# A change to a kernel

A Trainium2 kernel in raw Bass. Each change is traced through the code before it is run; then its result is given, and at the end why.

## The inputs

From the reference program:

~~~python
kernel_name = 'mk_audio_tower_d1_tok_audfeat512_r4_7a560d'
~~~

The reference program's inputs, by name, type and shape:

~~~text
x: float32 [8, 750, 128]
L0_tok_W: float32 [128, 640]
L0_tok_b: float32 [128]
L0_tok_gamma: float32 [128]
L0_tok_beta: float32 [128]
L0_attn_Wq: float32 [128, 128]
L0_attn_bq: float32 [128]
L0_attn_Wk: float32 [128, 128]
L0_attn_bk: float32 [128]
L0_ffn_pos_w: float32 [128, 1, 3]
L0_ffn_pos_b: float32 [128]
L0_ffn_qkv_w: float32 [384, 128]
L0_ffn_qkv_b: float32 [384]
L0_ffn_wo_w: float32 [128, 128]
L0_ffn_wo_b: float32 [128]
~~~

## The kernel

This version passes the check below. Parts that the changes do not touch are left out, as marked.

~~~python
from contextlib import ExitStack
import concourse.bass as bass
from concourse import mybir
P = 128
F32 = mybir.dt.float32
BF16 = mybir.dt.bfloat16
ALU = mybir.AluOpType
ACT = mybir.ActivationFunctionType
AX = mybir.AxisListType
S_AT = (15, 18, 21, 24, 27, 30)
P_AT = tuple(j + 4 for j in S_AT)
A_AT = tuple(j + 5 for j in S_AT)
FRONT = {(8, "G"): "h_rows0", (9, "F"): "h_rows1", (12, "F"): "xn_cols0", (12, "G"): "xn_cols1",
         (13, "F"): "q0", (13, "G"): "q1", (14, "F"): "k0", (14, "G"): "k1"}
for _t in range(6):
    FRONT |= {(S_AT[_t], "F"): f"S0.{_t}", (S_AT[_t], "G"): f"S1.{_t}",
              (P_AT[_t], "F"): f"P0.{_t}", (P_AT[_t], "G"): f"P1.{_t}", (A_AT[_t], "F"): f"A0.{_t}"}
Y_AT = A_AT[-1] + 1
FRONT |= {(Y_AT + 2, "F"): "y_cols0", (Y_AT + 2, "G"): "y_cols1", (Y_AT + 4, "F"): "qh0", (Y_AT + 4, "G"): "qh1",
          (Y_AT + 5, "F"): "kh0", (Y_AT + 5, "G"): "kh1", (Y_AT + 6, "F"): "v0", (Y_AT + 6, "G"): "v1"}
END = {(53, "F"): "o_cols0", (53, "G"): "o_cols1", (54, "F"): "out0", (54, "G"): "out1"}
FRONT_NO = {name: n for n, (_, name) in enumerate(sorted(FRONT.items()))}
END_NO = {name: n for n, (_, name) in enumerate(sorted(END.items()))}
FIRST, LAST_PERIOD = 8, 56
def audio_tower_kernel(nc: bass.Bass, x, tok_W, tok_b, tok_gamma, tok_beta, attn_Wq, attn_bq, attn_Wk, attn_bk,
                       pos_w, pos_b, qkv_w, qkv_b, wo_w, wo_b, out):
    B, T, C = x.shape
    TAPS = tok_W.shape[1] // C
    N = T - TAPS + 1
    H2 = N // 2
    NT = -(-N // P)
    NP = NT * P
    LAST = N - (NT - 1) * P
    XR = T // NT
    HEADS = 8
    D = C // HEADS
    DA = D + 1
    SCALE = float(C) ** -0.5
    EPS = 1e-5
    WEIGHT_LOADS = 16
    TPB = HEADS * NT
    BIG = float(2.0 ** 80)
    assert N == 2 * H2 and XR * NT == T and C == P and H2 <= 512 and NT == 6 and B % 2 == 0
    PAIRS = ((0, 0), (0, 1), (0, 2), (1, 0), (1, 1), (2, 0))
    RQ = len(PAIRS) * D
    NF, NE = len(FRONT), len(END)
    qk_parts = nc.dram_tensor("qk_parts", [B, 2, 3, C, NP], BF16, kind="Internal").ap()
    def front_no(fb, name):
        n = FRONT_NO[name]
        return n if isinstance(fb, int) and fb == 0 else (NF + NE) * fb - NE + n
    def end_no(b, name):
        before = 0 if isinstance(b, int) and b == B - 1 else NF
        return (NF + NE) * (b + 1) - NE + before + END_NO[name]
    with ExitStack() as ctx:
        def sb(name, shape, dt=F32):
            return ctx.enter_context(nc.sbuf_tensor(name, shape, dt))
        def sem(name):
            return ctx.enter_context(nc.semaphore(name))
        pair = [ctx.enter_context(nc.psum_tensor(f"pair{i}", [P, 2, 512], F32)) for i in range(4)]
        ident = sb("ident", [P, P])
        ident_bf = sb("ident_bf", [P, P], BF16)
# ... lines 62 to 92 left out
        h2 = sb("h2", [P, NT, P])
# ... lines 94 to 103 left out
        neg_max = sb("neg_max", [P, 1])
        prob = sb("prob", [P, NP])
        row_sum = sb("row_sum", [P, 1])
        row_inv = sb("row_inv", [P, 1])
        probT = sb("probT", [P, NT, P])
        att = sb("att", [P, P])
        yn = sb("yn", [P, NT, P])
# ... lines 111 to 115 left out
        rem = sb("rem", [P, 2, N])
        parts = sb("parts", [P, 2, 3, NP], BF16)
        v_rows = sb("v_rows", [P, NT, P])
        v_aug = sb("v_aug", [P, NT, HEADS, DA])
        stack = sb("stack", [P, 2, 2, NP], BF16)
        v_head = sb("v_head", [P, 2, NT, DA])
        top_a = sb("top_a", [P, 2, 8])
        top_b = sb("top_b", [P, 2, 8])
        rest = sb("rest", [P, 2, H2])
        shift = sb("shift", [P, 2, RQ + 1], BF16)
        pen = sb("pen", [P, 2, NP], BF16)
        wT = sb("wT", [P, 2, 2, 3 * P])
        o_raw = sb("o_raw", [P, B, NT, HEADS * DA])
# ... lines 129 to 135 left out
        s_mem = sem("memsets_done")
# ... lines 137 to 149 left out
        s_full = sem("job_done")
        s_drain = sem("job_copied_out")
# ... lines 152 to 158 left out
        s_yn = sem("yn_ready")
        s_nmax = sem("attn_max")
        s_prob = sem("attn_probs")
        s_rinv = sem("attn_inverse")
# ... lines 163 to 172 left out
        s_seen = sem("parts_seen")
        s_v = sem("values_ready")
        s_stack = [sem(f"stack{u}_loaded") for u in range(2)]
        s_vh = sem("v_head_ready")
        s_sc = sem("scores_ready")
        s_ta = sem("top_a_found")
        s_rest = sem("rest_ready")
        s_tb = sem("top_b_found")
        s_shift = sem("shift_ready")
        s_ones = sem("row_of_ones")
        s_row = sem("shift_row")
        s_rowc = sem("shift_row_in_stack")
        s_pen = sem("penalty_ready")
        s_st = sem("masked_scoresT")
        s_wT = sem("weightsT_ready")
        s_pv = sem("head_output")
        s_o = sem("o_raw_ready")
# ... lines 190 to 193 left out
        def halves(ap):
            return ap.rearrange("p (h n) -> p h n", h=2)
        def copied(eng, number):
            eng.wait_ge(s_drain, number + 1)
        def periods(eng_period, eng):
            for j in range(FIRST, TPB):
                eng_period(-1, j, front=0)
            for j in range(FIRST):
                eng_period(0, j, front=None)
            with eng.Fori(0, B - 1) as b:
                for j in range(FIRST, LAST_PERIOD):
                    eng_period(b, j, front=b + 1)
            for j in range(FIRST, LAST_PERIOD):
                eng_period(B - 1, j, front=None)
        def begun(b):
            return not (isinstance(b, int) and b < 0)
        def steps(b, j, lag):
            i = j - lag
            if isinstance(b, int) and (b < 0 or (b == 0 and i < 0) or (b == B - 1 and i >= TPB)):
                return None, None
            return i, b * TPB + i
        def job_bank(front, number):
            if isinstance(front, int):
                return pair[number // 2 % 2][:, number % 2, :], 4
            return pair[3][:, 0, :], 1
        def apart(ins):
            return ins.wait_op(s_id0, 2, "sem-ge")
        block = ctx.enter_context(nc.Block())
        @block.sync
# ... lines 223 to 290 left out
        def _(pool):
# ... lines 292 to 299 left out
            nc.gpsimd.affine_select(out=ident_bf[:], in_=ident_bf[:], compare_op=ALU.not_equal, fill=1.0,
                                    base=0, pattern=[[-1, P]], channel_multiplier=1).then_inc(s_id, 1)
            nc.gpsimd.memset(shift[:], 0.0).then_inc(s_mem, 1)
            nc.gpsimd.memset(real[:], 1.0).then_inc(s_mem, 1)
            nc.gpsimd.memset(neg_half[:], -0.5).then_inc(s_mem, 1)
            nc.gpsimd.memset(hb[:, N:NP], 0.0).then_inc(s_mem, 1)
            nc.gpsimd.memset(qT[:, N:NP], 0.0).then_inc(s_mem, 1)
            nc.gpsimd.memset(prob[:, N:NP], 0.0).then_inc(s_mem, 1)
            nc.gpsimd.memset(yT[:, 0:1], 0.0).then_inc(s_mem, 1)
            nc.gpsimd.memset(y2T[:, N:NP], 0.0).then_inc(s_mem, 1)
            nc.gpsimd.memset(parts[:, :, :, N:NP], 0.0).then_inc(s_mem, 1)
            nc.gpsimd.memset(pen[:, :, N:NP], 1.0).then_inc(s_mem, 1)
            nc.gpsimd.memset(v_aug[:, :, :, D:DA], 1.0).then_inc(s_mem, 1)
            pool.wait_ge(s_mem, 11)
            nc.gpsimd.affine_select(out=real[:], in_=real[:], compare_op=ALU.is_ge, fill=0.0, base=N - 1,
                                    pattern=[[-P, NT]], channel_multiplier=-1).then_inc(s_mem, 1)
            pool.wait_ge(s_w, 16 * WEIGHT_LOADS)
            nc.gpsimd.tensor_scalar(bq_s[:], vec[:, 3:4], SCALE, None, ALU.mult).then_inc(s_small, 1)
            nc.gpsimd.tensor_scalar(q2b_s[:], qkvb[:, 0, :], SCALE, None, ALU.mult).then_inc(s_small, 1)
            nc.gpsimd.tensor_scalar(posw1[:], posw[:, 1:2], 1.0, None, ALU.add).then_inc(s_small, 1)
            pool.wait_ge(s_bagg, 2)
            nc.gpsimd.tensor_tensor(tok_rstd[:], tok_ve[:], neg_half[:, 0:1], ALU.pow).then_inc(s_bpow, 1)
            pool.wait_ge(s_mem, 12)
            pool.wait_ge(s_small, 3)
            def front_ops(j, fb):
                for ln, at in ((0, 10), (1, Y_AT)):
                    if j == at:
                        pool.wait_ge(s_lmv, NT * (2 * fb + ln + 1))
                        apart(nc.gpsimd.tensor_scalar(ln_ve[:], ln_mv[:, :, 1], EPS, None, ALU.add)).then_inc(s_lve, 1)
                        pool.wait_ge(s_lve, 2 * fb + ln + 1)
                        nc.gpsimd.tensor_tensor(ln_pow[:], ln_ve[:], neg_half[:], ALU.pow).then_inc(s_lpow, 1)
                        pool.wait_ge(s_lpow, 2 * fb + ln + 1)
                        nc.gpsimd.tensor_tensor(ln_rstd[:], ln_pow[:], real[:], ALU.mult).then_inc(s_lrs, 1)
                if j in A_AT:
                    t = A_AT.index(j)
                    copied(pool, front_no(fb, f"A0.{t}"))
                    nc.gpsimd.tensor_tensor(h2[:, t, :], att[:], h1[:, t, :], ALU.add).then_inc(s_h2, 1)
                if j == Y_AT + 1:
                    pool.wait_ge(s_h2, NT * fb + NT)
                    for t in range(NT):
                        nc.gpsimd.tensor_tensor(hT[:, fb, P * t:P * (t + 1)], h2[:, t, :], wob_row[:], ALU.add
                                                ).then_inc(s_resid, 1)
                for w, name, at in ((0, "qh1", Y_AT + 5), (1, "kh1", Y_AT + 6)):
                    if j == at:
                        copied(pool, front_no(fb, name))
                        nc.gpsimd.tensor_tensor(rem[:, w, :], qf[:, w, :], parts[:, w, 0, 0:N], ALU.subtract
                                                ).then_inc(s_rem, 1)
                    if j == at + 1:
                        pool.wait_ge(s_rem, 2 * fb + w + 1)
                        pool.wait_ge(s_p2, 2 * fb + w + 1)
                        nc.gpsimd.tensor_tensor(parts[:, w, 2, 0:N], rem[:, w, :], parts[:, w, 1, 0:N], ALU.subtract
                                                ).then_inc(s_p3, 1)
                if j in (Y_AT + 8, Y_AT + 9):
                    f = j - Y_AT - 8
                    copied(pool, front_no(fb, "v1"))
                    if f == 0 and not isinstance(fb, int):
                        pool.wait_ge(s_vh, HEADS * fb)
                    for t in range(3 * f, 3 * f + 3):
                        nc.gpsimd.tensor_tensor(v_aug[:, t, :, 0:D], v_rows[:, t, :].rearrange("p (h d) -> p h d", d=D),
                                                vb_row[:].rearrange("p (h d) -> p h d", d=D), ALU.add).then_inc(s_v, 1)
            def period(b, j, front):
                i, n = steps(b, j, 1)
                if i is not None:
                    s = i % 2
                    if i % NT == 0:
                        u = (i // NT) % 2
                        if i % TPB == 0:
                            pool.wait_ge(s_v, NT * (b + i // TPB + 1))
                        if not (isinstance(b, int) and b == 0 and i < 2 * NT):
                            pool.wait_ge(s_pv, n - NT)
                        apart(nc.gpsimd.tensor_copy(v_head[:, u, :, :], v_aug[:, :, (i // NT) % HEADS, :])
                              ).then_inc(s_vh, 1)
                    pool.wait_ge(s_ta, n + 1)
                    if not (isinstance(b, int) and b == 0 and i < 2):
                        pool.wait_ge(s_row, n - 1)
                    apart(nc.gpsimd.tensor_scalar(shift[:, s, RQ:RQ + 1], top_a[:, s, 0:1], -1.0, None, ALU.mult)
                          ).then_inc(s_shift, 1)
                if front is not None:
                    front_ops(j, front)
                if begun(b) and j in (55,):
                    copied(pool, end_no(b, "out1"))
                    pool.wait_ge(s_out, 32 * b + 16)
                    for f in range(2):
                        nc.gpsimd.tensor_tensor(res[:, 3 * f:3 * f + 3, :].rearrange("p t c -> p (t c)"),
                                                proj[:, 3 * f:3 * f + 3, :].rearrange("p t c -> p (t c)"),
                                                hT[:, b, 3 * P * f:3 * P * (f + 1)], ALU.add).then_inc(s_res, 1)
            periods(period, pool)
        @block.tensor
        def _(pe):
            def mm(o, l, r, start=True, stop=True):
                return nc.tensor.matmul(o, lhsT=l, rhs=r, start=start, stop=stop, skip_group_check=True)
# ... lines 391 to 399 left out
            def tok(p, first):
                for u in range(2):
                    pe.wait_ge(s_xin[u], 16 * (p + 1))
                    if not first:
                        pe.wait_ge(s_xT, 2 * p + u - 1)
                    for t in range(NT):
                        last = nc.tensor.transpose(pair[u][:, t // 3, XR * (t % 3):XR * (t % 3 + 1)],
                                                   x_sb[0:XR, u, t, :], ident[0:XR, 0:XR])
                    last.then_inc(s_xps, 1)
                for u in range(2):
                    pe.wait_ge(s_xT, 2 * p + u + 1)
                    if not first:
                        pe.wait_ge(s_h, 2 * p + u - 1)
                    for f in range(2):
                        for c in range(TAPS):
                            last = mm(pair[2 + u][:, f, 0:H2], W_cols[:, c, :], xT[:, u, H2 * f + c:H2 * f + c + H2],
                                      c == 0, c == TAPS - 1)
                    last.then_inc(s_conv, 1)
            tok(0, True)
            with pe.Fori(1, B // 2) as p:
                tok(p, False)
            pe.wait_ge(s_xT, B)
            pe.wait_ge(s_h, B)
            obank = pair[3][:, 1, 0:DA]
            def turn(bank, blocks, src):
                for n, t in enumerate(blocks):
                    last = nc.tensor.transpose(bank[:, P * n:P * (n + 1)], src(t), ident[:])
                return last
            HALF = (range(0, 4), range(4, NT))
            def job(b, j, slot, front):
                if front is not None and (j, slot) in FRONT:
                    name, fb = FRONT[j, slot], front
                    number = front_no(fb, name)
                elif begun(b) and (j, slot) in END:
                    name, fb = END[j, slot], b
                    number = end_no(b, name)
                else:
                    return
                kind = name.split(".")[0][:-1]
                bank, in_turn = job_bank(front, number)
                if in_turn == 1 or name in ("q0", "S0.0") or kind == "A":
                    pe.wait_ge(s_drain, number)
                elif number >= in_turn:
                    pe.wait_ge(s_drain, number - in_turn + 1)
                half = int(name.split(".")[0][-1])
                t = int(name.split(".")[1]) if "." in name else None
                tokens = slice(H2 * half, H2 * (half + 1))
                if kind == "h_rows":
                    pe.wait_ge(s_hb, fb + 1)
                    last = turn(bank, HALF[half], lambda t: hb[:, P * t:P * (t + 1)])
                elif kind == "xn_cols":
                    pe.wait_ge(s_xn, fb + 1)
                    last = turn(bank, HALF[half], lambda t: xn[:, t, :])
                elif kind == "q":
                    last = mm(bank[:, 0:H2], Wq_sb[:], xnT[:, tokens])
                elif kind == "k":
                    last = mm(bank[:, 0:H2], Wk_sb[:], xnT[:, tokens])
                elif kind == "S":
                    last = mm(bank[:, 0:H2], qT[:, P * t:P * (t + 1)], kT[:, tokens])
                elif kind == "P":
                    pe.wait_ge(s_prob, NT * fb + t + 1)
                    last = turn(bank, HALF[half], lambda j: prob[:, P * j:P * (j + 1)])
                elif kind == "A":
                    for k in range(NT):
                        last = mm(bank[:, 0:P], probT[:, k, :], xn[:, k, :], k == 0, k == NT - 1)
                elif kind == "y_cols":
                    pe.wait_ge(s_yn, fb + 1)
                    last = turn(bank, HALF[half], lambda t: yn[:, t, :])
                elif kind in ("qh", "kh"):
                    pe.wait_ge(s_y2, fb + 1)
                    last = mm(bank[:, 0:H2], qkv_cols[:, ("qh", "kh").index(kind), :], y2T[:, tokens])
                elif kind == "v":
                    for n, k in enumerate(HALF[half]):
                        last = mm(bank[:, P * n:P * (n + 1)], y2T[:, P * k:P * (k + 1)], qkv_cols[:, 2, :])
                elif kind == "o_cols":
                    pe.wait_ge(s_on, fb + 1)
                    last = turn(bank, HALF[half], lambda t: o_n[:, t, :, :].rearrange("p h d -> p (h d)"))
                elif kind == "out":
                    for n, k in enumerate(HALF[half]):
                        last = mm(bank[:, P * n:P * (n + 1)], oT[:, P * k:P * (k + 1)], wo_cols[:])
                last.then_inc(s_full, 1)
            def period(b, j, front):
# ... lines 482 to 497 left out
                if i is not None:
                    s, u = i % 2, (i // NT) % 2
                    pe.wait_ge(s_rowc, n + 1)
                    pe.wait_ge(s_pen, n + 1)
                    if not (isinstance(b, int) and b == 0 and i < 1):
                        pe.wait_ge(s_wT, n)
                    for f in range(2):
                        o = pair[2][:, f, :]
                        for k in range(3):
# ... lines 507 to 509 left out
                               True, False)
                            last = mm(dst, pen[:, s, keys], neg_big[:], False, True)
                    last.then_inc(s_st, 1)
                job(b, j, "G", front)
                i, n = steps(b, j, 3)
                if i is not None and not (isinstance(b, int) and b == 0 and i < 1):
                    pe.wait_ge(s_o, n)
                i, n = steps(b, j, 1)
                if i is not None:
                    pe.wait_ge(s_shift, n + 1)
                    if not (isinstance(b, int) and b == 0 and i < 1):
                        pe.wait_ge(s_rowc, n)
                    mm(pair[3][0:RQ + 1, 1, P:2 * P], shift[:, i % 2, :], ident_bf[:]).then_inc(s_row, 1)
                i, n = steps(b, j, 3)
                if i is not None:
                    s, u = i % 2, (i // NT) % 2
                    if i % NT == 0:
                        pe.wait_ge(s_vh, b * HEADS + i // NT + 1)
                    pe.wait_ge(s_wT, n + 1)
                    for k in range(NT):
                        last = mm(obank, wT[:, s, k // 3, P * (k % 3):P * (k % 3 + 1)], v_head[:, u, k, :],
                                  k == 0, k == NT - 1)
                    last.then_inc(s_pv, 1)
            periods(period, pe)
        @block.scalar
        def _(act):
            act.wait_ge(s_wt, 2)
            nc.scalar.activation(W_cols[:, 0:3, :], pair[0][:, 0, 0:3 * P], ACT.Copy).then_inc(s_wc, 1)
            nc.scalar.activation(W_cols[:, 3:TAPS, :], pair[0][:, 1, 0:(TAPS - 3) * P], ACT.Copy).then_inc(s_wc, 1)
            nc.scalar.activation(qkv_cols[:], pair[1][:, 0, 0:3 * P], ACT.Copy).then_inc(s_wc, 1)
            nc.scalar.activation(wo_cols[:], pair[1][:, 1, 0:P], ACT.Copy).then_inc(s_wc, 1)
            def tok(p, first):
                for u in range(2):
                    act.wait_ge(s_xps, 2 * p + u + 1)
                    if not first:
                        act.wait_ge(s_conv, 2 * p + u - 1)
                    nc.scalar.activation(halves(xT[:, u, :]), pair[u][:, :, 0:T // 2], ACT.Copy).then_inc(s_xT, 1)
                for u in range(2):
                    act.wait_ge(s_conv, 2 * p + u + 1)
                    nc.scalar.activation(halves(hT[:, 2 * p + u, 0:N]), pair[2 + u][:, :, 0:H2], ACT.Relu,
                                         bias=vec[:, 0:1]).then_inc(s_h, 1)
            tok(0, True)
            with act.Fori(1, B // 2) as p:
                tok(p, False)
            act.wait_ge(s_bn, 1)
            act.wait_ge(s_small, 3)
            act.wait_ge(s_mem, 12)
            def copy_out(b, j, slot, front):
                if front is not None and (j, slot) in FRONT:
                    name, fb = FRONT[j, slot], front
                    number = front_no(fb, name)
                elif begun(b) and (j, slot) in END:
                    name, fb = END[j, slot], b
                    number = end_no(b, name)
                else:
                    return
                act.wait_ge(s_full, number + 1)
                bank, _ = job_bank(front, number)
                kind = name.split(".")[0][:-1]
                half = int(name.split(".")[0][-1])
                t = int(name.split(".")[1]) if "." in name else None
                tokens = slice(H2 * half, H2 * (half + 1))
                tiles = slice(4 * half, min(4 * half + 4, NT))
                width = P * (4, 2)[half]
                at = 4 * P * half
                wide, product = bank[:, 0:width], bank[:, 0:H2]
                if kind == "h_rows":
                    ins = nc.scalar.activation(h1[:, tiles, :], wide, ACT.Copy)
                elif kind == "xn_cols":
                    ins = nc.scalar.activation(xnT[:, at:at + width], wide, ACT.Copy)
                elif kind == "q":
                    ins = nc.scalar.activation(qT[:, tokens], product, ACT.Identity, bias=bq_s[:], scale=SCALE)
                elif kind == "k":
                    ins = nc.scalar.activation(kT[:, tokens], product, ACT.Identity, bias=vec[:, 4:5])
                elif kind == "S":
                    if half == 0 and not (isinstance(fb, int) and t == 0):
                        act.wait_ge(s_prob, NT * fb + t)
                    ins = nc.scalar.activation(att_sc[:, tokens], product, ACT.Copy)
                elif kind == "P":
                    ins = nc.scalar.activation(probT[:, tiles, :], wide, ACT.Copy)
                elif kind == "A":
                    act.wait_ge(s_rinv, NT * fb + t + 1)
                    if not (isinstance(fb, int) and t == 0):
                        act.wait_ge(s_h2, NT * fb + t)
                    ins = nc.scalar.activation(att[:], bank[:, 0:P], ACT.Copy, scale=row_inv[:])
                elif kind == "y_cols":
                    ins = nc.scalar.activation(yT[:, 1 + at:1 + at + width], wide, ACT.Copy)
                elif kind == "qh":
                    if half == 0 and not isinstance(fb, int):
                        act.wait_ge(s_stored, 96 * fb)
                    nc.scalar.activation(parts[:, 0, 0, tokens], product, ACT.Identity, bias=q2b_s[:], scale=SCALE
                                         ).then_inc(s_p1, 1)
                    ins = nc.scalar.activation(qf[:, 0, tokens], product, ACT.Identity, bias=q2b_s[:], scale=SCALE)
                elif kind == "kh":
                    nc.scalar.activation(parts[:, 1, 0, tokens], product, ACT.Identity, bias=qkvb[:, 1, :]
                                         ).then_inc(s_p1, 1)
                    ins = nc.scalar.activation(qf[:, 1, tokens], product, ACT.Identity, bias=qkvb[:, 1, :])
                elif kind == "v":
                    ins = nc.scalar.activation(v_rows[:, tiles, :], wide, ACT.Copy)
                elif kind == "o_cols":
                    ins = nc.scalar.activation(oT[:, at:at + width], wide, ACT.Copy)
                elif kind == "out":
                    ins = nc.scalar.activation(proj[:, tiles, :], wide, ACT.Copy)
                ins.then_inc(s_drain, 1)
            def period(b, j, front):
                if front is not None and j == FIRST:
                    nc.scalar.activation(hb[:, 0:N], hT[:, front, 0:N], ACT.Identity, bias=bn_bias[:],
                                         scale=bn_scale[:]).then_inc(s_hb, 1)
                i, n = steps(b, j, 4)
                if i is not None:
                    h = (i // NT) % HEADS
                    act.wait_ge(s_pv, n + 1)
                    nc.scalar.activation(o_raw[:, b + i // TPB, i % NT, DA * h:DA * (h + 1)],
                                         pair[3][:, 1, 0:DA], ACT.Copy).then_inc(s_o, 1)
                i, n = steps(b, j, 2)
                if i is not None:
                    act.wait_ge(s_row, n + 1)
                    nc.scalar.activation(stack[RQ:RQ + 1, (i // NT) % 2, 0, P * (i % NT):P * (i % NT + 1)],
                                         pair[3][RQ:RQ + 1, 1, P:2 * P], ACT.Copy).then_inc(s_rowc, 1)
                i, n = steps(b, j, 2)
                if i is not None:
                    s = i % 2
                    act.wait_ge(s_tb, n + 1)
                    if not (isinstance(b, int) and b == 0 and i < 2):
                        act.wait_ge(s_st, n - 1)
                    nc.scalar.activation(halves(pen[:, s, 0:N]), pair[s][:, :, 0:H2], ACT.Relu,
                                         bias=top_b[:, s, 7:8], scale=-1.0).then_inc(s_pen, 1)
                i, n = steps(b, j, 3)
                if i is not None:
                    act.wait_ge(s_st, n + 1)
                    if not (isinstance(b, int) and b == 0 and i < 2):
                        act.wait_ge(s_pv, n - 1)
                    nc.scalar.activation(wT[:, i % 2], pair[2][:, :, 0:3 * P], ACT.Exp).then_inc(s_wT, 1)
                copy_out(b, j, "F", front)
                copy_out(b, j, "G", front)
                if front is not None and j - 2 in S_AT:
                    t = S_AT.index(j - 2)
                    act.wait_ge(s_nmax, NT * front + t + 1)
                    nc.scalar.activation(prob[:, 0:N], att_sc[:], ACT.Exp, bias=neg_max[:],
                                         accum_out=row_sum[:]).then_inc(s_prob, 1)
                if front is not None and j == Y_AT + 2:
                    copied(act, front_no(front, "y_cols1"))
                    nc.scalar.activation(y2a[:], yT[:, 1:N + 1], ACT.Identity, bias=vec[:, 5:6],
                                         scale=posw1[:]).then_inc(s_y2a, 1)
            periods(period, act)
        @block.vector
        def _(dve):
            nc.vector.memset(stack[RQ:RQ + 1, :, 1, :], 1.0).then_inc(s_ones, 1)
            with dve.Fori(0, B // 2) as p:
                for u in range(2):
# ... lines 660 to 665 left out
            dve.wait_ge(s_bagg, 1)
            nc.vector.tensor_scalar(tok_ve[:], tok_mv[:, 1:2], EPS, None, ALU.add).then_inc(s_bagg, 1)
            dve.wait_ge(s_bpow, 1)
            dve.wait_ge(s_w, 16 * WEIGHT_LOADS)
            nc.vector.tensor_tensor(bn_scale[:], tok_rstd[:], vec[:, 1:2], ALU.mult).then_inc(s_bagg, 1)
            dve.wait_ge(s_bagg, 3)
            nc.vector.tensor_tensor(bn_tmp[:], tok_mv[:, 0:1], bn_scale[:], ALU.mult).then_inc(s_bagg, 1)
            dve.wait_ge(s_bagg, 4)
            nc.vector.tensor_tensor(bn_bias[:], vec[:, 2:3], bn_tmp[:], ALU.subtract).then_inc(s_bn, 1)
            dve.wait_ge(s_small, 3)
            def front_ops(j, slot, fb):
                at = j, slot
                for ln, src, dst, stats_at, mv_at, out_at, done in (
                        (0, h1, xn, {(9, "b"): (0, 1, 2), (10, "a"): (3, 4, 5)}, {(10, "b"): range(NT)}, 11, s_xn),
                        (1, h2, yn, {(A_AT[t] + 1, "a"): (t,) for t in range(NT)},
                         {(A_AT[t] + 1, "b"): (t,) for t in range(NT)}, Y_AT + 1, s_yn)):
                    for t in stats_at.get(at, ()):
                        if ln == 0:
                            if t in (0, 3):
                                copied(dve, front_no(fb, f"h_rows{t // 3}"))
                        else:
                            dve.wait_ge(s_h2, NT * fb + t + 1)
                        nc.vector.bn_stats(ln_stats[:, t, :], src[:, t, :]).then_inc(s_lst, 1)
                    for t in mv_at.get(at, ()):
                        dve.wait_ge(s_lst, NT * (2 * fb + ln) + t + 1)
                        apart(nc.vector.bn_aggr(ln_mv[:, t, :], ln_stats[:, t, :])).then_inc(s_lmv, 1)
                    if j == out_at:
                        if slot == "a":
# ... lines 694 to 697 left out
                                                           ln_rstd[:, t:t + 1], ALU.subtract, ALU.mult)
                        if slot == "b":
                            last.then_inc(done, 1)
                if slot == "a" and j - 1 in S_AT:
                    t = S_AT.index(j - 1)
                    copied(dve, front_no(fb, f"S1.{t}"))
                    nc.vector.tensor_reduce(neg_max[:], att_sc[:], AX.X, ALU.max, negate=True).then_inc(s_nmax, 1)
                if slot == "a" and j - 3 in S_AT:
                    t = S_AT.index(j - 3)
                    dve.wait_ge(s_prob, NT * fb + t + 1)
                    nc.vector.reciprocal(row_inv[:], row_sum[:]).then_inc(s_rinv, 1)
                if at == (Y_AT + 3, "a"):
                    dve.wait_ge(s_y2a, fb + 1)
                    nc.vector.scalar_tensor_tensor(y2b[:], yT[:, 0:N], posw[:, 0:1], y2a[:], ALU.mult, ALU.add
                                                   ).then_inc(s_y2b, 1)
                if at == (Y_AT + 3, "b"):
                    dve.wait_ge(s_y2b, fb + 1)
                    nc.vector.scalar_tensor_tensor(y2T[:, 0:N], yT[:, 2:N + 2], posw[:, 2:3], y2b[:],
                                                   ALU.mult, ALU.add).then_inc(s_y2, 1)
                for w, at_w in ((0, (Y_AT + 6, "a")), (1, (Y_AT + 7, "a"))):
                    if at == at_w:
                        dve.wait_ge(s_rem, 2 * fb + w + 1)
                        if w == 0 and not isinstance(fb, int):
                            dve.wait_ge(s_stored, 96 * fb)
                        nc.vector.tensor_copy(parts[:, w, 1, 0:N], rem[:, w, :]).then_inc(s_p2, 1)
            def period(b, j, front):
                i, n = steps(b, j, 1)
                started = not (isinstance(b, int) and b == 0 and i is not None and i < 2)
                if i is not None:
                    s = i % 2
                    scores = pair[s][:, :, 0:H2]
                    dve.wait_ge(s_sc, n + 1)
                    if started:
                        dve.wait_ge(s_shift, n - 1)
                    apart(nc.vector.max(top_a[:, s, :], scores)).then_inc(s_ta, 1)
                if front is not None:
                    front_ops(j, "a", front)
                if begun(b) and j == 52:
                    dve.wait_ge(s_o, (b + 1) * TPB)
                    nc.vector.reciprocal(o_inv[:].rearrange("p t h -> p (t h)"),
                                         o_raw[:, b].rearrange("p t (h d) -> p (t h) d", d=DA)[:, :, D]
                                         ).then_inc(s_oinv, 1)
                if i is not None:
                    dve.wait_ge(s_ta, n + 1)
                    apart(nc.vector.match_replace(rest[:], top_a[:, s, :], scores, -3.0e38)).then_inc(s_rest, 1)
                if front is not None:
                    front_ops(j, "b", front)
                if begun(b) and j == 52:
                    dve.wait_ge(s_oinv, b + 1)
                    nc.vector.tensor_tensor(o_n[:].rearrange("p t h d -> p (t h) d"),
                                            o_raw[:, b].rearrange("p t (h d) -> p (t h) d", d=DA)[:, :, 0:D],
                                            o_inv[:].rearrange("p t h -> p (t h)").unsqueeze(2).broadcast_to(
                                                [P, NT * HEADS, D]), ALU.mult).then_inc(s_on, 1)
                if i is not None:
                    dve.wait_ge(s_rest, n + 1)
                    if started:
                        dve.wait_ge(s_pen, n - 1)
                    apart(nc.vector.max(top_b[:, s, :], rest[:])).then_inc(s_tb, 1)
            periods(period, dve)
_INS = ['x', 'L0_tok_W', 'L0_tok_b', 'L0_tok_gamma', 'L0_tok_beta', 'L0_attn_Wq', 'L0_attn_bq', 'L0_attn_Wk',
        'L0_attn_bk', 'L0_ffn_pos_w', 'L0_ffn_pos_b', 'L0_ffn_qkv_w', 'L0_ffn_qkv_b', 'L0_ffn_wo_w', 'L0_ffn_wo_b']
_OUTS = [((8, 746, 128), 'float32')]
def kernel(**inputs):
# ... lines 761 to 766 left out
    for name in _INS:
        a = _np.ascontiguousarray(inputs[name])
        arrays[f"in_{name}_dram"] = a
        args.append(nc.dram_tensor(f"in_{name}_dram", a.shape, _mybir.dt.from_np(a.dtype), kind="ExternalInput").ap())
    for i, (shape, dtype) in enumerate(_OUTS):
        dt = _mybir.dt.from_np(_np.dtype(dtype))
        args.append(nc.dram_tensor(f"out_{i}_dram", shape, dt, kind="ExternalOutput").ap())
# ... lines 774 to 778 left out
~~~

## The check

Each version is built for the chip and then run in the instruction-level simulator with its race detector on. The run must end, and the outputs must be finite and agree with the reference within bounds. A version can fail by a data race, a semaphore race, a deadlock, NaN or inf, wrong values, a read of memory that it has not written, or a refusal by the build. The simulator fills memory that was never written with NaN and refuses most reads of bytes that still belong to an earlier tile. The race detector takes semaphore waits and drains, with what follows from them, as order. Queue order serves between TensorE's matmuls and transposes, except in the row-tile case below; on another engine it does not order a compute instruction's write after an earlier compute instruction's read, whatever the distance. It also counts as data races, when nothing orders them, two engines on one PSUM bank and 32-partition quadrant, reads included; two matmuls from different row tiles of one tiling mode into one bank and quadrant; and two Pool instructions in which different Q7 cores both read or both write the same 16 partitions, the cores being counted from each operand's start partition. A wait on an engine's compute instruction covers its earlier compute instructions. Most reads of SBUF or PSUM bytes last written under another tensor's name are refused, padding included.

## Change 1, to the kernel above

~~~diff
--- before.py
+++ after.py
@@ -8,17 +8,20 @@
 ACT = mybir.ActivationFunctionType
 AX = mybir.AxisListType
 S_AT = (15, 18, 21, 24, 27, 30)
+MAX_AT = tuple(j + 1 for j in S_AT)
+EXP_AT = tuple(j + 2 for j in S_AT)
 P_AT = tuple(j + 4 for j in S_AT)
 A_AT = tuple(j + 5 for j in S_AT)
-FRONT = {(8, "G"): "h_rows0", (9, "F"): "h_rows1", (12, "F"): "xn_cols0", (12, "G"): "xn_cols1",
-         (13, "F"): "q0", (13, "G"): "q1", (14, "F"): "k0", (14, "G"): "k1"}
+Y_AT = A_AT[-1] + 2
+FRONT = {(8, "F"): "h_rows0", (8, "G"): "h_rows1", (12, "F"): "xn_cols0", (12, "G"): "xn_cols1",
+         (13, "F"): "q0", (13, "G"): "q1", (14, "F"): "k0", (14, "G"): "k1",
+         (Y_AT + 2, "F"): "y_cols0", (Y_AT + 2, "G"): "y_cols1", (Y_AT + 5, "F"): "qh0", (Y_AT + 5, "G"): "qh1",
+         (Y_AT + 6, "F"): "kh0", (Y_AT + 6, "G"): "kh1", (Y_AT + 7, "F"): "v0", (Y_AT + 7, "G"): "v1"}
 for _t in range(6):
     FRONT |= {(S_AT[_t], "F"): f"S0.{_t}", (S_AT[_t], "G"): f"S1.{_t}",
-              (P_AT[_t], "F"): f"P0.{_t}", (P_AT[_t], "G"): f"P1.{_t}", (A_AT[_t], "F"): f"A0.{_t}"}
-Y_AT = A_AT[-1] + 1
-FRONT |= {(Y_AT + 2, "F"): "y_cols0", (Y_AT + 2, "G"): "y_cols1", (Y_AT + 4, "F"): "qh0", (Y_AT + 4, "G"): "qh1",
-          (Y_AT + 5, "F"): "kh0", (Y_AT + 5, "G"): "kh1", (Y_AT + 6, "F"): "v0", (Y_AT + 6, "G"): "v1"}
+              (P_AT[_t], "F"): f"P0.{_t}", (P_AT[_t], "G"): f"P1.{_t}", (A_AT[_t], "G"): f"A0.{_t}"}
 END = {(53, "F"): "o_cols0", (53, "G"): "o_cols1", (54, "F"): "out0", (54, "G"): "out1"}
+SLOT = {name: slot for (_, slot), name in (FRONT | END).items()}
 FRONT_NO = {name: n for n, (_, name) in enumerate(sorted(FRONT.items()))}
 END_NO = {name: n for n, (_, name) in enumerate(sorted(END.items()))}
 FIRST, LAST_PERIOD = 8, 56
@@ -104,7 +107,7 @@
         neg_max = sb("neg_max", [P, 1])
         prob = sb("prob", [P, NP])
         row_sum = sb("row_sum", [P, 1])
-        row_inv = sb("row_inv", [P, 1])
+        row_inv = sb("row_inv", [P, 2])
         probT = sb("probT", [P, NT, P])
         att = sb("att", [P, P])
         yn = sb("yn", [P, NT, P])
@@ -116,9 +119,8 @@
         rem = sb("rem", [P, 2, N])
         parts = sb("parts", [P, 2, 3, NP], BF16)
         v_rows = sb("v_rows", [P, NT, P])
-        v_aug = sb("v_aug", [P, NT, HEADS, DA])
+        v_aug = sb("v_aug", [P, B, NT, HEADS, DA])
         stack = sb("stack", [P, 2, 2, NP], BF16)
-        v_head = sb("v_head", [P, 2, NT, DA])
         top_a = sb("top_a", [P, 2, 8])
         top_b = sb("top_b", [P, 2, 8])
         rest = sb("rest", [P, 2, H2])
@@ -173,7 +175,6 @@
         s_seen = sem("parts_seen")
         s_v = sem("values_ready")
         s_stack = [sem(f"stack{u}_loaded") for u in range(2)]
-        s_vh = sem("v_head_ready")
         s_sc = sem("scores_ready")
         s_ta = sem("top_a_found")
         s_rest = sem("rest_ready")
@@ -212,10 +213,20 @@
             if isinstance(b, int) and (b < 0 or (b == 0 and i < 0) or (b == B - 1 and i >= TPB)):
                 return None, None
             return i, b * TPB + i
-        def job_bank(front, number):
+        def job_at(b, j, slot, front):
+            if front is not None and (j, slot) in FRONT:
+                return FRONT[j, slot], front, front_no(front, FRONT[j, slot])
+            if begun(b) and (j, slot) in END:
+                return END[j, slot], b, end_no(b, END[j, slot])
+            return None, None, None
+        def job_bank(front, name):
             if isinstance(front, int):
-                return pair[number // 2 % 2][:, number % 2, :], 4
-            return pair[3][:, 0, :], 1
+                return pair[FRONT_NO[name] // 2 % 2][:, FRONT_NO[name] % 2, :], 4
+            numbers = FRONT_NO if name in FRONT_NO else END_NO
+            back = [numbers[name] - n for other, n in numbers.items() if SLOT[other] == SLOT[name] and n < numbers[name]]
+            return pair[3][:, "FG".index(SLOT[name]), :], min(back, default=1)
+        def values_from(h):
+            return max(0, DA * (h + 1) - P)
         def apart(ins):
             return ins.wait_op(s_id0, 2, "sem-ge")
         block = ctx.enter_context(nc.Block())
@@ -309,7 +320,7 @@
             nc.gpsimd.memset(y2T[:, N:NP], 0.0).then_inc(s_mem, 1)
             nc.gpsimd.memset(parts[:, :, :, N:NP], 0.0).then_inc(s_mem, 1)
             nc.gpsimd.memset(pen[:, :, N:NP], 1.0).then_inc(s_mem, 1)
-            nc.gpsimd.memset(v_aug[:, :, :, D:DA], 1.0).then_inc(s_mem, 1)
+            nc.gpsimd.memset(v_aug[:, :, :, :, D:DA], 1.0).then_inc(s_mem, 1)
             pool.wait_ge(s_mem, 11)
             nc.gpsimd.affine_select(out=real[:], in_=real[:], compare_op=ALU.is_ge, fill=0.0, base=N - 1,
                                     pattern=[[-P, NT]], channel_multiplier=-1).then_inc(s_mem, 1)
@@ -330,8 +341,8 @@
                         nc.gpsimd.tensor_tensor(ln_pow[:], ln_ve[:], neg_half[:], ALU.pow).then_inc(s_lpow, 1)
                         pool.wait_ge(s_lpow, 2 * fb + ln + 1)
                         nc.gpsimd.tensor_tensor(ln_rstd[:], ln_pow[:], real[:], ALU.mult).then_inc(s_lrs, 1)
-                if j in A_AT:
-                    t = A_AT.index(j)
+                if j - 1 in A_AT:
+                    t = A_AT.index(j - 1)
                     copied(pool, front_no(fb, f"A0.{t}"))
                     nc.gpsimd.tensor_tensor(h2[:, t, :], att[:], h1[:, t, :], ALU.add).then_inc(s_h2, 1)
                 if j == Y_AT + 1:
@@ -339,7 +350,7 @@
                     for t in range(NT):
                         nc.gpsimd.tensor_tensor(hT[:, fb, P * t:P * (t + 1)], h2[:, t, :], wob_row[:], ALU.add
                                                 ).then_inc(s_resid, 1)
-                for w, name, at in ((0, "qh1", Y_AT + 5), (1, "kh1", Y_AT + 6)):
+                for w, name, at in ((0, "qh1", Y_AT + 6), (1, "kh1", Y_AT + 7)):
                     if j == at:
                         copied(pool, front_no(fb, name))
                         nc.gpsimd.tensor_tensor(rem[:, w, :], qf[:, w, :], parts[:, w, 0, 0:N], ALU.subtract
@@ -352,23 +363,13 @@
                 if j in (Y_AT + 8, Y_AT + 9):
                     f = j - Y_AT - 8
                     copied(pool, front_no(fb, "v1"))
-                    if f == 0 and not isinstance(fb, int):
-                        pool.wait_ge(s_vh, HEADS * fb)
                     for t in range(3 * f, 3 * f + 3):
-                        nc.gpsimd.tensor_tensor(v_aug[:, t, :, 0:D], v_rows[:, t, :].rearrange("p (h d) -> p h d", d=D),
+                        nc.gpsimd.tensor_tensor(v_aug[:, fb, t, :, 0:D], v_rows[:, t, :].rearrange("p (h d) -> p h d", d=D),
                                                 vb_row[:].rearrange("p (h d) -> p h d", d=D), ALU.add).then_inc(s_v, 1)
             def period(b, j, front):
                 i, n = steps(b, j, 1)
                 if i is not None:
                     s = i % 2
-                    if i % NT == 0:
-                        u = (i // NT) % 2
-                        if i % TPB == 0:
-                            pool.wait_ge(s_v, NT * (b + i // TPB + 1))
-                        if not (isinstance(b, int) and b == 0 and i < 2 * NT):
-                            pool.wait_ge(s_pv, n - NT)
-                        apart(nc.gpsimd.tensor_copy(v_head[:, u, :, :], v_aug[:, :, (i // NT) % HEADS, :])
-                              ).then_inc(s_vh, 1)
                     pool.wait_ge(s_ta, n + 1)
                     if not (isinstance(b, int) and b == 0 and i < 2):
                         pool.wait_ge(s_row, n - 1)
@@ -420,27 +421,25 @@
                 tok(p, False)
             pe.wait_ge(s_xT, B)
             pe.wait_ge(s_h, B)
-            obank = pair[3][:, 1, 0:DA]
+            obank = pair[3][:, 1, 3 * P:4 * P]
             def turn(bank, blocks, src):
                 for n, t in enumerate(blocks):
                     last = nc.tensor.transpose(bank[:, P * n:P * (n + 1)], src(t), ident[:])
                 return last
-            HALF = (range(0, 4), range(4, NT))
+            HALF = (range(0, 3), range(3, NT))
             def job(b, j, slot, front):
-                if front is not None and (j, slot) in FRONT:
-                    name, fb = FRONT[j, slot], front
-                    number = front_no(fb, name)
-                elif begun(b) and (j, slot) in END:
-                    name, fb = END[j, slot], b
-                    number = end_no(b, name)
-                else:
+                name, fb, number = job_at(b, j, slot, front)
+                if name is None:
                     return
                 kind = name.split(".")[0][:-1]
-                bank, in_turn = job_bank(front, number)
-                if in_turn == 1 or name in ("q0", "S0.0") or kind == "A":
+                bank, back = job_bank(front, name)
+                i, n = steps(b, j, 4)
+                if slot == "G" and i is not None:
+                    pe.wait_ge(s_o, n + 1)
+                if name in ("q0", "S0.0", "out0") or kind == "A":
                     pe.wait_ge(s_drain, number)
-                elif number >= in_turn:
-                    pe.wait_ge(s_drain, number - in_turn + 1)
+                elif not isinstance(number, int) or number >= back:
+                    pe.wait_ge(s_drain, number - back + 1)
                 half = int(name.split(".")[0][-1])
                 t = int(name.split(".")[1]) if "." in name else None
                 tokens = slice(H2 * half, H2 * (half + 1))
@@ -510,24 +509,27 @@
                                True, False)
                             last = mm(dst, pen[:, s, keys], neg_big[:], False, True)
                     last.then_inc(s_st, 1)
+                i, n = steps(b, j, 1)
+                if i is not None:
+                    pe.wait_ge(s_shift, n + 1)
+                    pe.wait_ge(s_rest, n + 1)
+                    mm(pair[i % 2][0:RQ + 1, 0, 3 * P:4 * P], shift[:, i % 2, :], ident_bf[:]).then_inc(s_row, 1)
                 job(b, j, "G", front)
                 i, n = steps(b, j, 3)
-                if i is not None and not (isinstance(b, int) and b == 0 and i < 1):
-                    pe.wait_ge(s_o, n)
-                i, n = steps(b, j, 1)
-                if i is not None:
-                    pe.wait_ge(s_shift, n + 1)
+                if i is not None:
+                    s, u = i % 2, (i // NT) % 2
+                    if i % TPB == 0:
+                        pe.wait_ge(s_v, NT * (b + i // TPB + 1))
+                    pe.wait_ge(s_wT, n + 1)
                     if not (isinstance(b, int) and b == 0 and i < 1):
-                        pe.wait_ge(s_rowc, n)
-                    mm(pair[3][0:RQ + 1, 1, P:2 * P], shift[:, i % 2, :], ident_bf[:]).then_inc(s_row, 1)
-                i, n = steps(b, j, 3)
-                if i is not None:
-                    s, u = i % 2, (i // NT) % 2
-                    if i % NT == 0:
-                        pe.wait_ge(s_vh, b * HEADS + i // NT + 1)
-                    pe.wait_ge(s_wT, n + 1)
+                        pe.wait_ge(s_o, n)
+                    name, _, number = job_at(b, j - 1, "G", front)
+                    if name is not None:
+                        copied(pe, number)
+                    first = values_from((i // NT) % HEADS)
                     for k in range(NT):
-                        last = mm(obank, wT[:, s, k // 3, P * (k % 3):P * (k % 3 + 1)], v_head[:, u, k, :],
+                        last = mm(obank, wT[:, s, k // 3, P * (k % 3):P * (k % 3 + 1)],
+                                  v_aug[:, b + i // TPB, k, :, :].rearrange("p h d -> p (h d)")[:, first:first + P],
                                   k == 0, k == NT - 1)
                     last.then_inc(s_pv, 1)
             periods(period, pe)
@@ -555,23 +557,18 @@
             act.wait_ge(s_small, 3)
             act.wait_ge(s_mem, 12)
             def copy_out(b, j, slot, front):
-                if front is not None and (j, slot) in FRONT:
-                    name, fb = FRONT[j, slot], front
-                    number = front_no(fb, name)
-                elif begun(b) and (j, slot) in END:
-                    name, fb = END[j, slot], b
-                    number = end_no(b, name)
-                else:
+                name, fb, number = job_at(b, j, slot, front)
+                if name is None:
                     return
                 act.wait_ge(s_full, number + 1)
-                bank, _ = job_bank(front, number)
+                bank, _ = job_bank(front, name)
                 kind = name.split(".")[0][:-1]
                 half = int(name.split(".")[0][-1])
                 t = int(name.split(".")[1]) if "." in name else None
                 tokens = slice(H2 * half, H2 * (half + 1))
-                tiles = slice(4 * half, min(4 * half + 4, NT))
-                width = P * (4, 2)[half]
-                at = 4 * P * half
+                tiles = slice(3 * half, 3 * half + 3)
+                width = 3 * P
+                at = width * half
                 wide, product = bank[:, 0:width], bank[:, 0:H2]
                 if kind == "h_rows":
                     ins = nc.scalar.activation(h1[:, tiles, :], wide, ACT.Copy)
@@ -591,7 +588,7 @@
                     act.wait_ge(s_rinv, NT * fb + t + 1)
                     if not (isinstance(fb, int) and t == 0):
                         act.wait_ge(s_h2, NT * fb + t)
-                    ins = nc.scalar.activation(att[:], bank[:, 0:P], ACT.Copy, scale=row_inv[:])
+                    ins = nc.scalar.activation(att[:], bank[:, 0:P], ACT.Copy, scale=row_inv[:, t % 2:t % 2 + 1])
                 elif kind == "y_cols":
                     ins = nc.scalar.activation(yT[:, 1 + at:1 + at + width], wide, ACT.Copy)
                 elif kind == "qh":
@@ -615,17 +612,11 @@
                 if front is not None and j == FIRST:
                     nc.scalar.activation(hb[:, 0:N], hT[:, front, 0:N], ACT.Identity, bias=bn_bias[:],
                                          scale=bn_scale[:]).then_inc(s_hb, 1)
-                i, n = steps(b, j, 4)
-                if i is not None:
-                    h = (i // NT) % HEADS
-                    act.wait_ge(s_pv, n + 1)
-                    nc.scalar.activation(o_raw[:, b + i // TPB, i % NT, DA * h:DA * (h + 1)],
-                                         pair[3][:, 1, 0:DA], ACT.Copy).then_inc(s_o, 1)
                 i, n = steps(b, j, 2)
                 if i is not None:
                     act.wait_ge(s_row, n + 1)
                     nc.scalar.activation(stack[RQ:RQ + 1, (i // NT) % 2, 0, P * (i % NT):P * (i % NT + 1)],
-                                         pair[3][RQ:RQ + 1, 1, P:2 * P], ACT.Copy).then_inc(s_rowc, 1)
+                                         pair[i % 2][RQ:RQ + 1, 0, 3 * P:4 * P], ACT.Copy).then_inc(s_rowc, 1)
                 i, n = steps(b, j, 2)
                 if i is not None:
                     s = i % 2
@@ -634,20 +625,29 @@
                         act.wait_ge(s_st, n - 1)
                     nc.scalar.activation(halves(pen[:, s, 0:N]), pair[s][:, :, 0:H2], ACT.Relu,
                                          bias=top_b[:, s, 7:8], scale=-1.0).then_inc(s_pen, 1)
+                copy_out(b, j - 1, "F", front)
                 i, n = steps(b, j, 3)
                 if i is not None:
                     act.wait_ge(s_st, n + 1)
                     if not (isinstance(b, int) and b == 0 and i < 2):
                         act.wait_ge(s_pv, n - 1)
                     nc.scalar.activation(wT[:, i % 2], pair[2][:, :, 0:3 * P], ACT.Exp).then_inc(s_wT, 1)
-                copy_out(b, j, "F", front)
-                copy_out(b, j, "G", front)
-                if front is not None and j - 2 in S_AT:
-                    t = S_AT.index(j - 2)
+                i, n = steps(b, j, 4)
+                if i is not None:
+                    h = (i // NT) % HEADS
+                    at = 3 * P + DA * h - values_from(h)
+                    act.wait_ge(s_pv, n + 1)
+                    nc.scalar.activation(o_raw[:, b + i // TPB, i % NT, DA * h:DA * (h + 1)],
+                                         pair[3][:, 1, at:at + DA], ACT.Copy).then_inc(s_o, 1)
+                copy_out(b, j - 1, "G", front)
+                if front is not None and j in EXP_AT:
+                    t = EXP_AT.index(j)
                     act.wait_ge(s_nmax, NT * front + t + 1)
+                    if not (isinstance(front, int) and t == 0):
+                        act.wait_ge(s_rinv, NT * front + t)
                     nc.scalar.activation(prob[:, 0:N], att_sc[:], ACT.Exp, bias=neg_max[:],
                                          accum_out=row_sum[:]).then_inc(s_prob, 1)
-                if front is not None and j == Y_AT + 2:
+                if front is not None and j == Y_AT + 3:
                     copied(act, front_no(front, "y_cols1"))
                     nc.scalar.activation(y2a[:], yT[:, 1:N + 1], ACT.Identity, bias=vec[:, 5:6],
                                          scale=posw1[:]).then_inc(s_y2a, 1)
@@ -677,8 +677,8 @@
                 at = j, slot
                 for ln, src, dst, stats_at, mv_at, out_at, done in (
                         (0, h1, xn, {(9, "b"): (0, 1, 2), (10, "a"): (3, 4, 5)}, {(10, "b"): range(NT)}, 11, s_xn),
-                        (1, h2, yn, {(A_AT[t] + 1, "a"): (t,) for t in range(NT)},
-                         {(A_AT[t] + 1, "b"): (t,) for t in range(NT)}, Y_AT + 1, s_yn)):
+                        (1, h2, yn, {(A_AT[t] + 2, "a"): (t,) for t in range(NT)},
+                         {(A_AT[t] + 2, "b"): (t,) for t in range(NT)}, Y_AT + 1, s_yn)):
                     for t in stats_at.get(at, ()):
                         if ln == 0:
                             if t in (0, 3):
@@ -698,23 +698,23 @@
                                                            ln_rstd[:, t:t + 1], ALU.subtract, ALU.mult)
                         if slot == "b":
                             last.then_inc(done, 1)
-                if slot == "a" and j - 1 in S_AT:
-                    t = S_AT.index(j - 1)
+                if slot == "b" and j in MAX_AT:
+                    t = MAX_AT.index(j)
                     copied(dve, front_no(fb, f"S1.{t}"))
                     nc.vector.tensor_reduce(neg_max[:], att_sc[:], AX.X, ALU.max, negate=True).then_inc(s_nmax, 1)
-                if slot == "a" and j - 3 in S_AT:
-                    t = S_AT.index(j - 3)
+                if slot == "a" and j - 1 in EXP_AT:
+                    t = EXP_AT.index(j - 1)
                     dve.wait_ge(s_prob, NT * fb + t + 1)
-                    nc.vector.reciprocal(row_inv[:], row_sum[:]).then_inc(s_rinv, 1)
-                if at == (Y_AT + 3, "a"):
+                    nc.vector.reciprocal(row_inv[:, t % 2:t % 2 + 1], row_sum[:]).then_inc(s_rinv, 1)
+                if at == (Y_AT + 4, "a"):
                     dve.wait_ge(s_y2a, fb + 1)
                     nc.vector.scalar_tensor_tensor(y2b[:], yT[:, 0:N], posw[:, 0:1], y2a[:], ALU.mult, ALU.add
                                                    ).then_inc(s_y2b, 1)
-                if at == (Y_AT + 3, "b"):
+                if at == (Y_AT + 4, "b"):
                     dve.wait_ge(s_y2b, fb + 1)
                     nc.vector.scalar_tensor_tensor(y2T[:, 0:N], yT[:, 2:N + 2], posw[:, 2:3], y2b[:],
                                                    ALU.mult, ALU.add).then_inc(s_y2, 1)
-                for w, at_w in ((0, (Y_AT + 6, "a")), (1, (Y_AT + 7, "a"))):
+                for w, at_w in ((0, (Y_AT + 7, "a")), (1, (Y_AT + 8, "a"))):
                     if at == at_w:
                         dve.wait_ge(s_rem, 2 * fb + w + 1)
                         if w == 0 and not isinstance(fb, int):
~~~

### Trace

1. Hunks, in order.
- Tables: `Y_AT` 36→37; h_rows at (8,F),(8,G); A jobs move to slot G; qh, kh, v at 42, 43, 44; new `SLOT`, `MAX_AT`, `EXP_AT`.
- `row_inv` becomes [P,2]; `v_aug` gains a B axis; `v_head` and `s_vh` go.
- `job_at`; `job_bank` gives F bank `pair[3][:,0]`, G bank `pair[3][:,1]` and a distance `back`; `values_from`.
- Pool: wider memset, h2 at A+1, rem at Y+6 and Y+7, `v_aug[:, fb]`, head copy removed.
- PE: `obank` is columns 384:512 of `pair[3][:,1]`; halves 3+3; G waits `s_o`; shift matmul goes to `pair[i%2][0:97,0,384:512]`; PV reads `v_aug`.
- ACT: job copies lag one period; `o_raw` copy moved; exp waits `s_rinv`.
- DVE: stats, max, reciprocal, y2 and parts copies retimed.

2. Shapes. N=746, H2=373, DA=17, NF=46. G jobs write at most columns 0:384, below `obank`. `values_from(h)` is 0 for h≤6 and 8 for h=7; that window ends at 136, the row length. The read offset is 384 for h=0, 486 for h=6, 495 for h=7, ending at 512. Halves match on both sides: `HALF` 0..2 and 3..5, `width = 3 * P`. DVE stats of tiles 0–2 follow h_rows0, 3–5 follow h_rows1.

3. Space. `v_aug` grows from 3264 to 26112 bytes per partition, less 816 for `v_head`. Several declarations are left out, so the total cannot be formed.

4. Who writes `v_aug` before PV reads a 128-wide window? The memset writes the ones column for all batches and Pool waits `s_mem` 12. Six adds per batch write all eight heads. PE waits `s_v, NT * (b + i // TPB + 1)`: 6 at b=0, j=3; 6(b+2) at j=51 (i=48), met by Pool periods 45 and 46. Each batch has its own slice, so the removed `s_vh` wait guarded nothing that remains. The removed `s_pv, n - NT` wait guarded `v_head` only.

5. Can two engines meet on `pair[3][:,1]`?
- G job at j against the `o_raw` read of step j−4: `pe.wait_ge(s_o, n + 1)`.
- G job against the copy of the previous G: q1 (number 5, back 2) waits `s_drain` 4, which is xn_cols1.
- PV at j against that `o_raw` read: `s_o, n`. Against the copy of G(j−1): `copied(pe, number)`.
- ACT's copy of G(j) in period j+1 against PV at j: it follows `act.wait_ge(s_pv, n + 1)` for step j−3.
- Last batch, j=53, 54: no steps remain, and `s_on` follows `s_o` at (b+1)·48.
PV's `start` clears bits, not data, as the Trainium skill's page "PSUM — Partial Sum Buffer" states, and each G group has all its matmuls issued before it. The bank is guarded in every pairing.

6. Shift matmul in the scores bank. DVE reads step i's scores in `max` and `match_replace`; PE waits `s_rest, n + 1`, covering both. ACT's row copy and `pen` read follow `act.wait_ge(s_row, n + 1)`. Columns 384:512 miss the scores at 0:373. The dropped `s_rowc, n` wait: the earlier reader of this region is the row copy of step i−2, and the masked-score block just above waits `s_rowc, n + 1` for its own step, i−1 or i−2 by its lag, which covers it. The waits of the next scores matmul are left out; `s_pen` follows the row copy on ACT.

7. F bank. h_rows0 has back 1 and waits for every earlier copy (46 at fb=1). P0.0 has back 2 (S0.1), S0.2 back 3 (P0.0), y_cols0 back 3 (P0.5). Data waits: q0, S0.0, out0 and A wait `s_drain, number`; A0.t directly follows P1.t in sorted order. The prologue keeps four banks with back 4.

8. Softmax chain, S=15 for t=0. S1.0 is copied in ACT 16, max at DVE 16b, exp at ACT 17, reciprocal 18a, P at 19, A at 20, copy at 21.
- `prob`: exp t=1 in ACT 20 follows the copy of (19,G), which waited `s_full` for P1.0.
- `row_sum`: exp t=1 waits `s_rinv` 1.
- `row_inv`: t=1 is written at 21a into column 1 while ACT 21 reads column 0; t=2 is written at 24a after `s_prob` 3, from ACT 23, later than that read.
- `neg_max`: max t=1 waits the S1.1 copy in ACT 19, after exp t=0.
- `att_sc`: the S0.1 copy waits `s_prob` 1. `att`: `s_h2` wait kept.
For t=5: A at 35, copy and h2 at 36, stats 37a, aggregate 37b, Pool at `Y_AT` 37 waits `s_lmv` 12 at fb=0. The counts agree.

9. Tail. y_cols 39, copies and y2a in ACT 40, y2b and y2T 41, qh 42, rem w=0 at 43, kh 43, DVE copy 44a, p3 w=0 and rem w=1 at 44, DVE 45a, p3 w=1 at 45, v copied in ACT 45. All lie within the prologue's last period, 47. END copies fall in 54 and 55, before Pool's `res` wait on out1 is met. store_parts and load_stack are left out, as is the guard of the first scores against the v0, v1 copies from `pair[0]`.

10. Do lagged copies close a cycle?
- h_rows1 (8,G), back 1, needs ACT 9's F copy. Ahead of it ACT needs `s_row` for step 7, issued in PE 8 before `job(b, j, "G")`, and `s_tb` from DVE 8. o_cols1 at 53 has the same shape. No cycle.
- DVE 16b waits ACT 16's G copy; `s_rest` is raised before slot b, and ACT 16 needs only DVE 15's `s_tb`.
- q0 (13,F) needs ACT 13's G copy, behind `wT` of step 10 and `o_raw` of step 9. PV 9 ran in PE 12. `s_st` for step 10 comes from PE 12 if the masked-score lag is 2; at lag 3 with job F ahead of it there would be a cycle. That lag is left out; the printed pairs (row 1→2, PV 3→4) have ACT one period behind PE, which fits lag 2 against `wT` at 3.

11. Operands. All PSUM outputs stay inside one bank in fp32, and Pool touches SBUF only. The PV moving operand now carries the loop register in `v_aug[:, b + i // TPB, ...]`; the printed PE code has no other such operand, and the Trainium skill does not say whether the build accepts it. The memset has strides that are uniform at 17 elements. This stays an open risk, not a shown fault.

12. Weighing. No printed line gives a fault. Open points: first a build refusal over the register-indexed matmul operand or SBUF space, then a cycle if the unseen lag were 3 or a race in unseen waits. The riskiest new access is PV writing `obank` in the bank that ACT drains for G jobs, closed by `copied(pe, number)` and `pe.wait_ge(s_o, n)`. The version is expected to pass.

Verdict before the run: it passes the check (chance of passing: 66 in 100).

### Result

The version passed the check.

## Why change 1 passed

A near version failed with a data race:

~~~text
PsumBankConflict: PSUM bank conflict (core 0): PE WRITE(pair3) and the earlier Activation READ(pair3) both use PSUM bank 7, partitions 0-31, and nothing orders them: the earlier instruction is Activation instruction #110 and engine PE is only synchronized with Activation instructions through #109.
Prior Instruction I-5091 : ACT Activation wait:S[job_done]>=R[Activation_tmp_5088] out=[dt.float32@h1_set+384:[[768, 128], [1, 384]]] in=[dt.float32@pair3_set+512:[[1024, 128], [1, 384]], 0, 1, 0] func=ActivationFunctionType.Copy  update:S[job_copied_out]++1
[cut]
~~~

From that version to this one:

~~~diff
--- before.py
+++ after.py
@@ -214,4 +214,10 @@
                 return None, None
             return i, b * TPB + i
+        def job_at(b, j, slot, front):
+            if front is not None and (j, slot) in FRONT:
+                return FRONT[j, slot], front, front_no(front, FRONT[j, slot])
+            if begun(b) and (j, slot) in END:
+                return END[j, slot], b, end_no(b, END[j, slot])
+            return None, None, None
         def job_bank(front, name):
             if isinstance(front, int):
@@ -423,11 +429,6 @@
             HALF = (range(0, 3), range(3, NT))
             def job(b, j, slot, front):
-                if front is not None and (j, slot) in FRONT:
-                    name, fb = FRONT[j, slot], front
-                    number = front_no(fb, name)
-                elif begun(b) and (j, slot) in END:
-                    name, fb = END[j, slot], b
-                    number = end_no(b, name)
-                else:
+                name, fb, number = job_at(b, j, slot, front)
+                if name is None:
                     return
                 kind = name.split(".")[0][:-1]
@@ -523,4 +524,7 @@
                     if not (isinstance(b, int) and b == 0 and i < 1):
                         pe.wait_ge(s_o, n)
+                    name, _, number = job_at(b, j - 1, "G", front)
+                    if name is not None:
+                        copied(pe, number)
                     first = values_from((i // NT) % HEADS)
                     for k in range(NT):
@@ -554,11 +558,6 @@
             act.wait_ge(s_mem, 12)
             def copy_out(b, j, slot, front):
-                if front is not None and (j, slot) in FRONT:
-                    name, fb = FRONT[j, slot], front
-                    number = front_no(fb, name)
-                elif begun(b) and (j, slot) in END:
-                    name, fb = END[j, slot], b
-                    number = end_no(b, name)
-                else:
+                name, fb, number = job_at(b, j, slot, front)
+                if name is None:
                     return
                 act.wait_ge(s_full, number + 1)
~~~

The tightest place is PSUM bank 7, `pair[3][:, 1, :]`. After the change it holds both the G jobs (columns 0:384) and `obank` (384:512), and ACT copies a G job one period late through `copy_out(b, j - 1, "G", front)`. That copy stands after the `o_raw` read of step j−4, so PV's `pe.wait_ge(s_o, n)` in period j stops one ACT instruction short of it. This fits the message: PE is synchronized through #109 and the read is #110.

The message's read, I-5091, is a 384-wide Copy from `pair3_set+512` into `h1_set+384`: h_rows1, slot (8,"G"), copied in ACT period 9 inside the loop. The PE write is not named; it is likely PV's first `mm(obank, ...)` of period 9, whose columns are disjoint from those read.

The rule comes from the Trainium skill's page "PSUM — Partial Sum Buffer": two engines on one bank and quadrant collide even on disjoint columns. The message agrees with it.

The passing version adds `job_at(b, j - 1, "G", front)` and `copied(pe, number)` ahead of PV, which waits for `s_drain` to reach `number + 1`, raised by that copy. Before the change the loop's jobs all used `pair[3][:, 0, :]`, a different bank from `obank`. The chip is not run.

The trace in hindsight. Step 5 decided it: it paired PV with the lagged G copy and closed it with `copied(pe, number)`, the line the near version lacked. One item of step 1 is false: it lists the DVE reciprocal as retimed, but `j - 3 in S_AT` and `j - 1 in EXP_AT` are the same period, slot a both times, and only its output column changed; the verdict did not rest on it. The result settles, for this build and simulator, the SBUF total (step 3), the cycle that lag 3 would have made (step 10) and the register-indexed `v_aug[:, b + i // TPB, ...]` matmul operand (step 11). Steps 6, 9 and 10 rested on left-out lines: the masked-score lag, the next scores matmul's waits, store_parts and load_stack. Step 10 inferred lag 2 from neighbouring pairs.

To carry over. When a change puts a second matmul output into a PSUM bank that ACT drains, or delays that drain by a period, list every ACT read of the bank in queue order. Check that each PE write waits on the last of them that can precede it; disjoint columns give no protection.
